# Edge-array loads: row split of each load, division between the two hardware DMA queues, and the semaphore counts they feed

A Trainium2 kernel in raw Bass, reviewed for correctness before it was run.

## The reference

~~~python
import numpy as np
import jax
import jax.numpy as jnp
def _softmax(x, axis=-1):
    return jax.nn.softmax(x, axis=axis)
def _gelu(x):
    return jax.nn.gelu(x, approximate=True)
def _silu(x):
    return jax.nn.silu(x)
def _sigmoid(x):
    return jax.nn.sigmoid(x)
def _layernorm(x, axis=-1, eps=1e-05):
    m = jnp.mean(x, axis=axis, keepdims=True)
    v = jnp.var(x, axis=axis, keepdims=True)
    return (x - m) / jnp.sqrt(v + eps)
def _scatter_add(tgt, idx, src, axis=0):
    return tgt.at[idx].add(src)
def _segment_sum(src, seg, n):
    return jax.ops.segment_sum(src, seg, n)
kernel_name = 'mk_gnn_resnorm_d2_gnn_r32_7043e0'
def setup_inputs(seed: int=0):
    np.random.seed(seed)
    _w = jnp.asarray
    def _rec_inputs():
        import jax
        import jax.numpy as jnp
        _gk = jax.random.key(seed)
        x = -0.0001884 + 1 * jax.random.normal(jax.random.fold_in(_gk, 1), (3125, 256), jnp.float32)
        src = jax.random.randint(jax.random.fold_in(_gk, 2), (50000,), 0, 3125, jnp.int32)
        dst = jnp.minimum((3125 * jax.random.uniform(jax.random.fold_in(_gk, 3), (50000,)) ** 2.0).astype(jnp.int32), 99999)
        _o = jnp.argsort(dst, stable=True)
        src = src[_o]
        dst = dst[_o]
        edge_type_4 = jax.random.randint(jax.random.fold_in(_gk, 13), (50000,), 0, 4, jnp.int32)
        edge_weight = -0.000423496 + 0.100023 * jax.random.normal(jax.random.fold_in(_gk, 14), (50000,), jnp.float32)
        return (x, src, dst, edge_type_4, edge_weight)
    x, src, dst, edge_type_4, edge_weight = _rec_inputs()
    def _L0_gnn_setup():
        import jax, jax.numpy as jnp
        import numpy as np
        BLOCK_DIMS = [8] * 32
        def _mask_indices():
            d = sum(BLOCK_DIMS)
            mask = np.ones((d, d), dtype=np.int8)
            off = 0
            for b in BLOCK_DIMS:
                mask[off:off + b, off:off + b] = 0
                off += b
            rows, cols = np.nonzero(mask)
            return (d, rows.astype(np.int32), cols.astype(np.int32))
        key = jax.random.key(seed)
        k1, k2 = jax.random.split(key)
        d, rows, cols = _mask_indices()
        N = 15625
        X = jax.random.normal(k1, (N, d), dtype=jnp.float32)
        w_est = 0.1 * jax.random.normal(k2, (rows.shape[0],), dtype=jnp.float32)
        return {'X': X, 'w_est': w_est, 'rows': jnp.asarray(rows), 'cols': jnp.asarray(cols)}
    _L0_gnn_all = _L0_gnn_setup()
    _L0_gnn_in = {k: v for k, v in _L0_gnn_all.items() if k in ()}
    del _L0_gnn_all
    def _L1_gnn_setup():
        import jax, jax.numpy as jnp
        import numpy as np
        N_NODES = 50000
        N_EDGES = 25000
        DIM = 256
        DEPTH = 4
        N_REL = 4
        EPS = 1e-05
        def _rgcn_layer(X, W, root, bias, gamma, beta, src, dst, etype, inv_deg):
            h = jnp.einsum('ni,rio->rno', X, W)
            msg = h[etype, src] * inv_deg[:, None]
            agg = jax.ops.segment_sum(msg, dst, num_segments=X.shape[0])
            out = agg + X @ root + bias
            mu = jnp.mean(out, axis=-1, keepdims=True)
            var = jnp.mean(jnp.square(out - mu), axis=-1, keepdims=True)
            out = (out - mu) * jax.lax.rsqrt(var + EPS) * gamma + beta
            out = jax.nn.elu(out)
            return out + X
        key = jax.random.key(seed)
        ks = jax.random.split(key, 8)
        scale = 1.0 / np.sqrt(DIM)
        return {'node_embedding': jax.random.normal(ks[0], (N_NODES, DIM), jnp.float32), 'weights': jax.random.normal(ks[1], (DEPTH, N_REL, DIM, DIM), jnp.float32) * scale, 'roots': jax.random.normal(ks[2], (DEPTH, DIM, DIM), jnp.float32) * scale, 'biases': jax.random.normal(ks[3], (DEPTH, DIM), jnp.float32) * 0.01, 'ln_gamma': jnp.ones((DEPTH, DIM), jnp.float32), 'ln_beta': jnp.zeros((DEPTH, DIM), jnp.float32), 'edge_index': jax.random.randint(ks[4], (2, N_EDGES), 0, N_NODES, jnp.int32), 'edge_type': jax.random.randint(ks[5], (N_EDGES,), 0, N_REL, jnp.int32)}
    _L1_gnn_all = _L1_gnn_setup()
    _L1_gnn_in = {k: v for k, v in _L1_gnn_all.items() if k in ('weights', 'roots', 'biases', 'ln_gamma', 'ln_beta')}
    del _L1_gnn_all
    return {'x': x, 'src': src, 'dst': dst, 'edge_type_4': edge_type_4, 'edge_weight': edge_weight, 'L1_gnn_weights': _L1_gnn_in['weights'], 'L1_gnn_roots': _L1_gnn_in['roots'], 'L1_gnn_biases': _L1_gnn_in['biases'], 'L1_gnn_ln_gamma': _L1_gnn_in['ln_gamma'], 'L1_gnn_ln_beta': _L1_gnn_in['ln_beta']}
def reference(x, src, dst, edge_type_4, edge_weight, L1_gnn_weights, L1_gnn_roots, L1_gnn_biases, L1_gnn_ln_gamma, L1_gnn_ln_beta):
    import jax
    import jax.numpy as jnp
    def _L0_gnn_ref(X, w_est, rows, cols):
        import jax, jax.numpy as jnp
        import numpy as np
        BLOCK_DIMS = [8] * 32
        def _mask_indices():
            d = sum(BLOCK_DIMS)
            mask = np.ones((d, d), dtype=np.int8)
            off = 0
            for b in BLOCK_DIMS:
                mask[off:off + b, off:off + b] = 0
                off += b
            rows, cols = np.nonzero(mask)
            return (d, rows.astype(np.int32), cols.astype(np.int32))
        d = X.shape[1]
        W = jnp.zeros((d, d), dtype=X.dtype).at[rows, cols].set(w_est)
        return X @ W
    def _L1_gnn_ref(node_embedding, weights, roots, biases, ln_gamma, ln_beta, edge_index, edge_type):
        import jax, jax.numpy as jnp
        import numpy as np
        N_NODES = 50000
        N_EDGES = 25000
        DIM = 256
        DEPTH = 4
        N_REL = 4
        EPS = 1e-05
        def _rgcn_layer(X, W, root, bias, gamma, beta, src, dst, etype, inv_deg):
            h = jnp.einsum('ni,rio->rno', X, W)
            msg = h[etype, src] * inv_deg[:, None]
            agg = jax.ops.segment_sum(msg, dst, num_segments=X.shape[0])
            out = agg + X @ root + bias
            mu = jnp.mean(out, axis=-1, keepdims=True)
            var = jnp.mean(jnp.square(out - mu), axis=-1, keepdims=True)
            out = (out - mu) * jax.lax.rsqrt(var + EPS) * gamma + beta
            out = jax.nn.elu(out)
            return out + X
        src, dst = (edge_index[0], edge_index[1])
        cnt = jnp.zeros((node_embedding.shape[0], N_REL), node_embedding.dtype)
        cnt = cnt.at[dst, edge_type].add(1.0)
        inv_deg = 1.0 / jnp.maximum(cnt[dst, edge_type], 1.0)
        X = node_embedding
        for l in range(DEPTH):
            X = _rgcn_layer(X, weights[l], roots[l], biases[l], ln_gamma[l], ln_beta[l], src, dst, edge_type, inv_deg)
        return X
    edge_index = jnp.stack([src, dst])
    x = _layernorm(x + _L0_gnn_ref(x, edge_weight, src, dst), axis=-1)
    x = _layernorm(x + _L1_gnn_ref(x, L1_gnn_weights, L1_gnn_roots, L1_gnn_biases, L1_gnn_ln_gamma, L1_gnn_ln_beta, edge_index, edge_type_4), axis=-1)
    return x
_drawn_inputs = setup_inputs
def setup_inputs(seed=0):
    import zlib
    import numpy as np
    out = dict(_drawn_inputs(seed))
    spreads = {'L1_gnn_ln_gamma': (1.0, 0.2), 'L1_gnn_ln_beta': (0.0, 0.1)}
    factors = {'L1_gnn_biases': 8.0}
    for name, (base, spread) in spreads.items():
        noise = np.random.default_rng([zlib.crc32(name.encode()), seed]).standard_normal(out[name].shape)
        drawn = base * np.exp(spread * noise) if base else spread * noise
        out[name] = jnp.asarray(drawn.astype(out[name].dtype))
    for name, factor in factors.items():
        out[name] = (out[name] * factor).astype(out[name].dtype)
    return out
~~~

## The kernel before

This version passed the check below.

Parts that the change does not touch are left out, as marked.

~~~python
import concourse.bass as bass
from concourse import mybir
from contextlib import ExitStack
F32 = mybir.dt.float32
I32 = mybir.dt.int32
BF16 = mybir.dt.bfloat16
ALU = mybir.AluOpType
ACT = mybir.ActivationFunctionType
AX = mybir.AxisListType
P = 128
N = 3125
D = 256
E = 50000
L = 4
R = 4
NT = -(-N // P)
NP = NT * P
J = 4
GE = J * P
NG = -(-E // GE)
SLOTS = 49
CYC = NG * J // SLOTS
assert CYC * SLOTS == NG * J
KH = D // P
EPS = 1e-5
KEY = 4096
BIAS = SLOTS + J
HS = 32
NH = NP // HS
NB = 5 * D
TB_COLS = 29
NC = NG * J
LEAST = 3
OVER = LEAST * J - 1
T_LO, T_HI, T_SB = 0, 2, 4
T_LM, T_LG, T_LC, T_P, T_TOTAL = 8, 12, 16, 20, 21
T_C, T_E, T_W, T_GB, T_V, T_REL = 24, 56, 88, 120, 152, 184
T_END = T_REL + NG
def program(nc, x, src, dst, etype, eweight, weights, roots, biases, gammas, betas, out):
    h_rows = [nc.dram_tensor(f"h_rows{i}", [NP, R * D], F32, kind="Internal").ap() for i in range(2)]
    x1_rows = nc.dram_tensor("x1_rows", [P, NT * D], F32, kind="Internal").ap()
    ctx = ExitStack()
    with ctx:
        def sb(name, shape, dt=F32):
            return ctx.enter_context(nc.sbuf_tensor(name, shape, dt))
        def pb(name):
            return ctx.enter_context(nc.psum_tensor(name, [P, 512], F32))
        def sem(name):
            return ctx.enter_context(nc.semaphore(name))
        X = sb("X", [P, NT, D])
        XT = sb("XT", [P, KH, NP])
# ... lines 52 to 57 left out
        beta_b = sb("beta_b", [P, L, D])
        nat_dst_i = ringf[0:NG, 0:512].bitcast(I32)
        nat_src_i = ringf[0:NG, 512:1024].bitcast(I32)
        nat_typ_i = ringf[0:NG, 1024:1536].bitcast(I32)
        nat_w = ringf[0:NG, 1536:2048]
        nat_src = ringf[0:NG, 2048:2560]
        nat_typ = ringf[0:NG, 2560:3072]
# ... lines 65 to 73 left out
        OS = ringf[:, 5120:5632].bitcast(BF16).rearrange("p (j n) -> p j n", j=J)
        OD = ringf[:, 5632:6656].bitcast(BF16).rearrange("p (j c n) -> p j c n", j=J, c=4)
# ... lines 76 to 81 left out
        place = sb("place", [P, NG, 2, J])
        S = sb("S", [P, 2 * J, P])
        dst_c = ecol[:, 0, :, :].rearrange("p g j -> p (g j)")
        inv_c = ecol[:, 1, :, :].rearrange("p g j -> p (g j)")
        hot_s = sb("hot_s", [P, 2, J, NH], BF16)
        hot_n = sb("hot_n", [P, 2, J, P], BF16)
        work = sb("work", [P, 8, D])
        xo, z2, z3, y, z, zm, ze, yo = (work[:, i, :] for i in range(8))
        hot_t = work[0:NH, 0:4, :].rearrange("p (b a) d -> p b (a d)", b=2)
        Wm = S[:, J:2 * J, :].rearrange("p (k a) n -> p k (a n)", k=KH)
        dup = sb("dup", [P, J])
        wlast = sb("wlast", [P, 3, J], BF16)
        ident = sb("ident", [P, P])
        ident_h = sb("ident_h", [P, P], BF16)
        ones = sb("ones", [P, P])
        iota = sb("iota", [P, NP])
        tbase = sb("tbase", [P, NT])
        tri = sb("tri", [P, NT])
        grow = sb("grow", [P, NG])
        nxt_i = sb("nxt_i", [NG, 1], I32)
        nxt = sb("nxt", [NG, 1])
        cmp = sb("cmp", [NG, 2, J, NT])
        cmp_g = sb("cmp_g", [NG, 2, NT])
        bad = sb("bad", [NG, 3])
        colv = sb("colv", [NT, 28])
        coli = sb("coli", [NT, 2], I32)
        rowv = sb("rowv", [1, 8])
        roww = sb("roww", [1, NT])
        relr = sb("relr", [1, NG])
        relr2 = sb("relr2", [1, NG])
        zeros = sb("zeros", [P, D], BF16)
        relw = sb("relw", [NT, NG])
        relx = sb("relx", [NT, NG])
        tabf = sb("tabf", [1, T_END])
        tab = sb("tab", [1, T_END], I32)
        cntm = sb("cntm", [NH, P])
        invd = sb("invd", [NH, P])
        looked = S[:, 0:J, :]
        hst = sb("hst", [P, 2, R * D])
        st6 = sb("st6", [P, 6])
        mvx = sb("mvx", [P, NT, 2])
        vex, rvx, rhx, *rsx = (work[:, 4, 32 * i:32 * i + NT] for i in range(7))
        hbx = work[:, 5, 0:NT].bitcast(I32)
        mv = sb("mv", [P, 2])
        veps = sb("veps", [P, 1])
        half_bits = sb("half_bits", [P, 1], I32)
        rs = [sb(f"rs{k}", [P, 1]) for k in range(4)]
        rsv = [sb(f"rsv{k}", [P, 1]) for k in range(3)]
        rsh = [sb(f"rsh{k}", [P, 1]) for k in range(3)]
        accs = [pb(f"acc{i}") for i in range(2)]
        acc = accs[0]
        tr = pb("tr")
        hp = [pb(f"hp{i}") for i in range(2)]
        rowb = pb("rowb")
        pw = ctx.enter_context(nc.psum_tensor("pw", [P, KH, 512], F32))
        hps = ((hp[0][:], hp[1][:]), (pw[:, 0, :], pw[:, 1, :]))
        cnt_ps = acc[0:NH, 0:P]
        names = """ld_nat_a ld_nat_b ld_nxt ld_x ld_w ld_par nat_zero ground made nat_conv nat_join nat_split col_tr col_out
                   tb_cmp tb_cols tb_rows tb_table tab_ready
                   wm_zero key_masked key_row_ready w_split w_src_dist w_src_hot w_ready w_dup w_last w_dst_hot w_hot w_mm w_upd
                   x_tr xT_ready x_mm x_stats x_mv x_newton
                   hot_ready cnt_mm cnt_max inv_ready hot_tr hot_t_ready inv_mm inv_found
                   S_ready agg_mm tiles_landed passed
                   y_ready n_stats n_mv n_newton n_gamma n_beta n_min n_exp n_elu
                   xn_ready xn_tr xnT_ready h_mm h_out h_stored0 h_stored1
                   x1_saved x1_back f_sum f_stats f_mv f_newton f_norm out_stored""".split()
        s = {n: sem(n) for n in names}
        landed = [sem(f"landed{k}") for k in range(SLOTS)]
        block = ctx.enter_context(nc.Block())
        MAXS = NT * NG * L
        MAXV = NT * NC * L
        def entry(eng, col, lo, hi):
            return eng.value_load(tab[0:1, bass.ds(col, 1)], min_val=lo, max_val=hi)
        def tile_bounds(eng, t):
            return entry(eng, t + T_LO, 0, NG - 2), entry(eng, t + T_HI, 2, NG), entry(eng, t + T_SB, 0, MAXS)
        def tile_visits(eng, t):
            return entry(eng, t + T_C, 0, NC - LEAST * J), entry(eng, t + T_E, LEAST * J, NC), entry(eng, t + T_W, 0, MAXV)
        @block.sync
        def _(sp):
            sp.wait_ge(s["nat_zero"], 5)
            full, rest = (NG - 1) * GE, E - (NG - 1) * GE
            for a, b in ((dst, nat_dst_i), (src, nat_src_i), (etype, nat_typ_i), (eweight, nat_w)):
                sp.dma_start(b[0:NG - 1, :], a[0:full].rearrange("(g e) -> g e", e=GE)).then_inc(s["ld_nat_a"], 16)
                sp.dma_start(b[NG - 1:NG, 0:rest], a[full:E].rearrange("(g e) -> g e", e=rest)).then_inc(s["ld_nat_b"], 16)
            sp.dma_start(nxt_i[0:NG - 2, :], dst[GE:full].rearrange("(g e) -> g e", e=GE)[:, 0:1],
                         allow_slow_non_contiguous=True).then_inc(s["ld_nxt"], 16)
            sp.dma_start(nxt_i[NG - 2:NG - 1, :], dst[full:full + 1].rearrange("(g e) -> g e", e=1)).then_inc(s["ld_nxt"], 16)
            sp.dma_start(X[:, 0:NT - 1, :], x[0:(NT - 1) * P, :].rearrange("(t p) d -> p t d", p=P)).then_inc(s["ld_x"], 16)
            sp.dma_start(X[0:N - (NT - 1) * P, NT - 1, :], x[(NT - 1) * P:N, :]).then_inc(s["ld_x"], 16)
            for l in range(L):
                for k in range(KH):
                    for r in range(R):
                        sp.dma_start(wts[:, l, k, r * D:(r + 1) * D], weights[l, r, k * P:(k + 1) * P, :]).then_inc(s["ld_w"], 16)
                    sp.dma_start(wts[:, l, k, R * D:NB], roots[l, k * P:(k + 1) * P, :]).then_inc(s["ld_w"], 16)
            for a, b in ((biases, bias_b), (gammas, gamma_b), (betas, beta_b)):
                sp.dma_start(b[:], a.rearrange("(o l) d -> o l d", o=1).to_broadcast([P, L, D])).then_inc(s["ld_par"], 16)
            sp.wait_ge(s["tab_ready"], 1)
            passes = entry(sp, T_P, 1, NT)
            with sp.Fori(0, L) as l:
                lc = entry(sp, l + T_LC, 0, L * NT * CYC)
                with sp.Fori(0, passes) as p:
                    with sp.Fori(0, CYC) as c:
                        for k in range(SLOTS):
                            sp.wait_ge(landed[k], (lc + p * CYC + c + 1) * 16)
                            sp.sem_inc(s["tiles_landed"], 1)
        @block.gpsimd
        def _(pool):
            pool.memset(nat_dst_i, NP).then_inc(s["nat_zero"], 1)
            pool.memset(nat_src_i, 0).then_inc(s["nat_zero"], 1)
            pool.memset(nat_typ_i, 0).then_inc(s["nat_zero"], 1)
            pool.memset(nat_w, 0.0).then_inc(s["nat_zero"], 1)
            pool.memset(X[:, NT - 1, :], 0.0)
            pool.memset(nxt_i[:], NP).then_inc(s["nat_zero"], 1)
            pool.memset(ident[:], 0.0)
            pool.memset(ones[:], 1.0)
            pool.memset(later, 1.0)
            pool.memset(tri[:], 0.0)
            pool.memset(zeros[:], 0.0)
            pool.memset(ecol[:, :, NG, :], 0.0)
            pool.iota(iota[:], [[1, NP]], base=0, channel_multiplier=0, allow_small_or_imprecise_dtypes=True)
            pool.iota(tbase[:], [[P, NT]], base=0, channel_multiplier=0, allow_small_or_imprecise_dtypes=True)
            pool.iota(grow[:], [[J, NG]], base=0, channel_multiplier=0, allow_small_or_imprecise_dtypes=True).then_inc(s["ground"], 1)
            pool.wait_ge(s["ground"], 1)
            pool.affine_select(out=ident[:], in_=ident[:], compare_op=ALU.not_equal, fill=1.0, base=0,
                               pattern=[[-1, P]], channel_multiplier=1)
            pool.affine_select(out=later, in_=later, compare_op=ALU.is_gt, fill=0.0, base=0,
                               pattern=[[1, GE]], channel_multiplier=-1)
            pool.affine_select(out=tri[:], in_=tri[:], compare_op=ALU.is_ge, fill=1.0, base=0,
                               pattern=[[-1, NT]], channel_multiplier=1).then_inc(s["made"], 1)
            pool.wait_ge(s["w_mm"], 2)
            pool.wait_ge(s["w_ready"], 1)
            passes = entry(pool, T_P, 1, NT)
            def gathers(l, h_gather):
                pool.wait_ge(s["h_stored0"], (l + 1) * (16 * (NT // 2 + 1)))
                pool.wait_ge(s["h_stored1"], (l + 1) * (16 * (NT // 2)))
                pool.sem_inc(s["passed"], 1)
                lm = entry(pool, l + T_LM, 0, MAXV)
                with pool.Fori(0, passes) as p:
                    for g in range(NG):
                        rel = entry(pool, T_REL + g, 1, MAXV)
                        pool.wait_ge(s["agg_mm"], lm + p * NC + rel)
                        pool.sem_inc(s["passed"], 1)
                        for j in range(J):
                            k = (g * J + j) % SLOTS
                            pool.indirect_dma_start(ring[:, k, :], None, h_gather,
                                                    bass.IndirectOffsetOnAxis(ap=idx[:, g * J + j:g * J + j + 1], axis=0)).then_inc(landed[k], 16)
            with pool.Fori(0, L // 2) as two:
                for half in range(2):
                    gathers(two * 2 + half, h_rows[half].rearrange("n (r d) -> (n r) d", r=R))
        @block.tensor
        def _(pe):
            pe.sem_inc(s["agg_mm"], BIAS)
            pe.sem_inc(s["w_src_hot"], J)
            pe.sem_inc(s["w_mm"], 1)
            pe.sem_inc(s["w_upd"], 2)
            for n in ("cnt_mm", "hot_tr", "hot_t_ready", "inv_mm", "inv_found"):
                pe.sem_inc(s[n], 2)
            pe.wait_ge(s["made"], 1)
            pe.wait_ge(s["nat_join"], 4)
            for a, arr in enumerate((nat_dst, nat_src, nat_key, nat_w, nat_idx, nat_hi, nat_lo)):
                bank = (tr, rowb)[a % 2]
                if a >= 2:
                    pe.wait_ge(s["col_out"], a - 1)
                for j in range(J):
# ... lines 246 to 248 left out
            for k in range(2):
                nc.tensor.matmul(acc[0:NT, 8 * k:8 * k + 1], cmp_g[:, k, :], ones[0:NG, 0:1], start=True, stop=True)
            for k in range(2):
                for j in range(J):
                    nc.tensor.matmul(acc[0:NT, 24 + 8 * k:25 + 8 * k], cmp[:, k, j, :], ones[0:NG, 0:1], start=j == 0, stop=j == J - 1)
            nc.tensor.matmul(acc[0:NT, 16:17], ones[0:NG, 0:NT], bad[:, 2:3], start=True, stop=True).then_inc(s["tb_rows"], 1)
            pe.wait_ge(s["tb_cols"], TB_COLS)
            nc.tensor.matmul(acc[0:1, 32:34], colv[:, 6:7], ident[0:NT, 0:2], start=True, stop=True)
            nc.tensor.matmul(acc[0:1, 36:38], colv[:, 8:9], ident[0:NT, 0:2], start=True, stop=True)
            nc.tensor.matmul(acc[0:1, 40:42], colv[:, 9:10], tri[0:NT, 0:2], start=True, stop=False)
            nc.tensor.matmul(acc[0:1, 40:42], colv[:, 10:11], ident[0:NT, 0:2], start=False, stop=True)
            nc.tensor.matmul(acc[0:1, 44:45], colv[0:1, 3:4], ones[0:1, 0:1], start=True, stop=True)
            nc.tensor.matmul(acc[0:1, 48:49], colv[:, 22:23], ones[0:NT, 0:1], start=True, stop=True)
            nc.tensor.matmul(acc[0:1, 64:64 + NT], colv[:, 24:25], ident[0:NT, 0:NT], start=True, stop=True)
            nc.tensor.matmul(acc[0:1, 96:96 + NT], colv[:, 26:27], ident[0:NT, 0:NT], start=True, stop=True)
            nc.tensor.matmul(acc[0:1, 128:128 + NT], colv[:, 22:23], tri[0:NT, :], start=True, stop=True)
            nc.tensor.matmul(acc[0:1, 160:160 + NT], colv[:, 22:23], tri[0:NT, :], start=True, stop=False)
            nc.tensor.matmul(acc[0:1, 160:160 + NT], colv[:, 27:28], ident[0:NT, 0:NT], start=False, stop=True)
            nc.tensor.matmul(acc[0:1, 192:192 + NG], ones[0:NT, 0:1], relx[:], start=True, stop=True).then_inc(s["tb_rows"], 1)
            pe.wait_ge(s["tab_ready"], 1)
            pe.wait_ge(s["w_split"], 5)
            def key_row_out(q):
                pe.wait_ge(s["key_masked"], q + 1)
                nc.tensor.matmul(rowb[:], ones[0:NG, :], key_row, start=True, stop=True).then_inc(s["key_row_ready"], 1)
            for t in range(KH):
                lo_t, end_t, sb_t = tile_bounds(pe, t)
                key_row_out(sb_t + lo_t + t)
                with pe.Fori(lo_t, end_t) as g:
# ... lines 277 to 281 left out
                    for c in range(3):
                        pe.wait_ge(s["w_hot"], w * 3 + (c + 1))
                        for j in range(J):
                            for k in range(KH):
                                rhs = OD[:, j, 0:2, :].rearrange("p c n -> p (c n)") if c == 0 else OD[:, j, c + 1, :]
                                m = nc.tensor.matmul(pw[:, k, 0 if c == 0 else P:2 * P], OS[:, j, k * P:(k + 1) * P], rhs,
                                                     start=j == 0 and c == 0, stop=j == J - 1, skip_group_check=True)
                    m.then_inc(s["w_mm"], 1)
            def columns_of(t):
# ... lines 291 to 327 left out
            pe.wait_ge(s["ld_w"], 16 * L * KH * (R + 1))
            turn(0, 0, first=True)
            for t in range(NT):
                if t + 1 < NT:
                    turn(t + 1, t + 1)
                node_products(t, t, 0, t - 1 if t > 1 else None)
            pe.wait_ge(s["y_ready"], NT)
            nc.tensor.matmul(cnt_ps, zeros[:, 0:NH], zeros[:, 0:P], start=True, stop=True)
            with pe.Fori(0, NG // 2) as two:
                for half in range(2):
                    g = two * 2 + half
                    pe.wait_ge(s["hot_ready"], g + 1)
                    for j in range(J):
                        m = nc.tensor.matmul(cnt_ps, hot_s[:, half, j, :], hot_n[:, half, j, :],
                                             start=False, stop=True, skip_group_check=True)
                    m.then_inc(s["cnt_mm"], 1)
            def turn_hot(g, half):
                pe.wait_ge(s["hot_ready"], g + (NG + 1))
                pe.wait_ge(s["hot_t_ready"], g + 1)
                for j in range(J):
                    m = nc.tensor.transpose((rowb, tr)[half][:].bitcast(BF16)[0:NH, j * P:(j + 1) * P], hot_s[:, half, j, :], ident_h[:])
                m.then_inc(s["hot_tr"], 1)
            def look_up(g, half):
                pe.wait_ge(s["hot_t_ready"], g + 3)
                pe.wait_ge(s["inv_found"], g + 1)
                for j in range(J):
                    m = nc.tensor.matmul(hp[half][:, j * P:(j + 1) * P], hot_t[:, half, j * P:(j + 1) * P], invd[:], start=True, stop=True)
                m.then_inc(s["inv_mm"], 1)
            pe.wait_ge(s["inv_ready"], 1)
            pe.wait_ge(s["xnT_ready"], NT)
            pe.wait_ge(s["h_out"], 2 * NT)
            turn_hot(0, 0)
            with pe.Fori(0, NG // 2 - 1) as two:
                for half in range(2):
                    g = two * 2 + half
                    turn_hot(g + 1, 1 - half)
                    look_up(g, half)
            turn_hot(NG - 1, 1)
            look_up(NG - 2, 0)
            look_up(NG - 1, 1)
            def aggregate(l, t, lm, lg):
                lo_t, end_t, w_t = tile_visits(pe, t)
                gb_t = entry(pe, T_GB + t, 0, MAXV)
                pe.wait_ge(s["y_ready"], l * NT + (NT if t == 0 else t + (NT - 1)))
                for k in range(KH):
                    nc.tensor.matmul(accs[t % 2][:, 0:D], XT[:, k, columns_of(t)],
                                     wts[:, bass.ds(l, 1), k, R * D:NB].rearrange("p a c -> p (a c)"),
                                     start=k == 0, stop=True, skip_group_check=True)
                def four(c, at):
                    for j in range(J):
                        pe.wait_ge(s["S_ready"], lm + w_t + c + (j + 1))
                        pe.wait_ge(s["tiles_landed"], lg + gb_t + c + (j + 1))
                        nc.tensor.matmul(accs[t % 2][:, 0:D], S[:, at * J + j, :],
                                         ring[:, bass.ds((c + j) % SLOTS, 1), :].rearrange("p a d -> p (a d)"),
                                         start=False, stop=True, skip_group_check=True).then_inc(s["agg_mm"], 1)
                for i in range(2):
                    four(lo_t + i * J, i)
                with pe.Fori(lo_t + 2 * J, end_t, J) as c:
                    four(c, 0)
            with pe.Fori(0, L - 1) as l:
                lm = entry(pe, l + T_LM, 0, MAXV)
                lg = entry(pe, l + T_LG, 0, MAXV)
                for t in range(NT):
                    aggregate(l, t, lm, lg)
                    if t > 0:
                        e = l * NT + (t + NT - 1)
                        turn(e, t - 1)
                        node_products(e, t - 1, l + 1, e if t == 1 else e - 1)
                e = l * NT + (2 * NT - 1)
                turn(e, NT - 1)
                node_products(e, NT - 1, l + 1, e - 1)
            lm = entry(pe, T_LM + L - 1, 0, MAXV)
            lg = entry(pe, T_LG + L - 1, 0, MAXV)
            for t in range(NT):
                aggregate(L - 1, t, lm, lg)
        @block.scalar
        def _(act):
            def tile_columns(t):
                return XT[:, :, t * P:(t + 1) * P]
            def transposed(e, t):
                act.wait_ge(s["xn_tr"], e + 1)
                nc.scalar.activation(tile_columns(t), tr[:, 0:D].rearrange("p (k n) -> p k n", k=KH), ACT.Copy).then_inc(s["xnT_ready"], 1)
            def products_out(e, t, layer, stored):
                half = t % 2
                if stored is not None:
                    act.wait_ge(s[f"h_stored{half}"], stored * 16)
                for b in range(2):
                    act.wait_ge(s["h_mm"], e * 2 + (b + 1))
                    nc.scalar.activation(hst[:, half, b * 512:(b + 1) * 512], hps[half][b], ACT.Copy).then_inc(s["h_out"], 1)
                act.wait_ge(s["h_out"], e * 2 + 2)
                act.dma_start(h_rows[layer][t * P:(t + 1) * P, :], hst[:, half, :]).then_inc(s[f"h_stored{half}"], 16)
            def x_transposed(t):
                act.wait_ge(s["x_tr"], t + 1)
                act.sem_inc(s["passed"], 1)
                nc.scalar.activation(tile_columns(t), rowb[:, 0:D].rearrange("p (k n) -> p k n", k=KH), ACT.Copy).then_inc(s["xT_ready"], 1)
            act.wait_ge(s["tab_ready"], 1)
            nc.scalar.activation(hst[:, 0, 0:1], iota[:, 0:1], ACT.Abs)
            for t in range(KH):
                lo_t, end_t, sb_t = tile_bounds(act, t)
                with act.Fori(lo_t, end_t) as g:
                    w = sb_t + g
                    act.wait_ge(s["w_src_hot"], w * J + J)
                    act.sem_inc(s["passed"], 1)
                    for j in range(J):
                        nc.scalar.activation(src_dist[:, j, :], iota[:, 0:D], ACT.Abs, scale=-1.0,
                                             bias=ecol[:, 1, bass.ds(g, 1), j:j + 1].rearrange("p a j -> p (a j)")).then_inc(s["w_src_dist"], 1)
                    act.wait_ge(s["w_mm"], w + 1)
                    for j in range(J):
                        act.wait_ge(s["w_src_dist"], w * J + (j + 1))
                        nc.scalar.activation(OS[:, j, :], src_dist[:, j, :], ACT.Relu, bias=ones[:, 0:1], scale=-1.0).then_inc(s["w_src_hot"], 1)
            for t in range(NT):
                x_transposed(t)
            transposed(0, 0)
            for t in range(NT):
                if t + 1 < NT:
                    transposed(t + 1, t + 1)
                products_out(t, t, 0, t // 2 if t > 1 else None)
            act.wait_ge(s["xn_ready"], NT)
            act.dma_start(x1_rows, X[:].rearrange("p t d -> p (t d)")).then_inc(s["x1_saved"], 16)
            with act.Fori(0, NG // 2) as two:
                for half in range(2):
                    g = two * 2 + half
                    act.wait_ge(s["hot_tr"], g + 3)
                    act.wait_ge(s["inv_mm"], g + 1)
                    nc.scalar.activation(hot_t[:, half, :], (rowb, tr)[half][:].bitcast(BF16)[0:NH, 0:GE], ACT.Copy).then_inc(s["hot_t_ready"], 1)
            def elu_exp(el):
                act.wait_ge(s["n_min"], el + 1)
                nc.scalar.activation(ze, zm, ACT.Exp).then_inc(s["n_exp"], 1)
            for l in range(L - 1):
                for t in range(NT):
                    elu_exp(l * NT + t)
                    transposed(l * NT + (t + NT), t)
                    products_out(l * NT + (t + NT), t, (l + 1) % 2, (l + 1) * (NT // 2 + 1 - t % 2) + t // 2)
            act.wait_ge(s["h_mm"], L * NT * 2)
            act.dma_start(x1.rearrange("p t d -> p (t d)"), x1_rows).then_inc(s["x1_back"], 16)
            def store_out(t):
                act.wait_ge(s["f_norm"], t + 1)
                act.dma_start(out[bass.ds(t * P, P), :], yo).then_inc(s["out_stored"], 16)
            elu_exp((L - 1) * NT)
            with act.Fori(1, NT) as t:
                store_out(t - 1)
                elu_exp((L - 1) * NT + t)
            act.wait_ge(s["f_norm"], NT)
            act.dma_start(out[(NT - 1) * P:N, :], yo[0:N - (NT - 1) * P, :]).then_inc(s["out_stored"], 16)
            act.wait_ge(s["out_stored"], 16 * NT)
        @block.vector
        def _(dve):
            v = nc.vector
            dve.wait_ge(s["ld_nat_a"], 16 * 4)
            dve.wait_ge(s["ld_nat_b"], 16 * 4)
            v.tensor_copy(nat_dst, nat_dst_i)
            v.tensor_copy(nat_src, nat_src_i)
            v.tensor_copy(nat_typ, nat_typ_i).then_inc(s["nat_conv"], 1)
            dve.wait_ge(s["nat_conv"], 1)
            v.scalar_tensor_tensor(out=nat_key, in0=nat_src, scalar=float(KEY), in1=nat_dst, op0=ALU.mult, op1=ALU.add).then_inc(s["nat_join"], 1)
            v.scalar_tensor_tensor(out=nat_idx, in0=nat_src, scalar=float(R), in1=nat_typ, op0=ALU.mult, op1=ALU.add).then_inc(s["nat_join"], 1)
            v.tensor_scalar(nat_hi_i, nat_dst_i, HS.bit_length() - 1, None, ALU.logical_shift_right).then_inc(s["nat_split"], 1)
            v.tensor_scalar(nat_lo_i, nat_dst_i, HS - 1, None, ALU.bitwise_and).then_inc(s["nat_split"], 1)
            dve.wait_ge(s["nat_split"], 2)
            v.tensor_copy(nat_hi, nat_hi_i).then_inc(s["nat_join"], 1)
            v.scalar_tensor_tensor(out=nat_lo, in0=nat_lo_i, scalar=float(R), in1=nat_typ, op0=ALU.mult, op1=ALU.add).then_inc(s["nat_join"], 1)
            dve.wait_ge(s["made"], 1)
            dve.wait_ge(s["ld_nxt"], 32)
            v.tensor_scalar(cmp_g[:, 0, :], tbase[0:NG, :], nat_dst[:, 0:1], float(-P), ALU.subtract, ALU.is_gt)
            v.tensor_scalar(cmp_g[:, 1, :], tbase[0:NG, :], nat_dst[:, GE - 1:GE], 0.0, ALU.subtract, ALU.is_gt)
            for j in range(J):
                m = v.tensor_scalar(cmp[:, 0, j, :], tbase[0:NG, :], nat_dst[:, j * P:j * P + 1], float(-P), ALU.subtract, ALU.is_gt)
            m.then_inc(s["tb_cmp"], 1)
            for j in range(J):
                m = v.tensor_scalar(cmp[:, 1, j, :], tbase[0:NG, :], nat_dst[:, (j + 1) * P - 1:(j + 1) * P], 0.0, ALU.subtract, ALU.is_gt)
            m.then_inc(s["tb_cmp"], 1)
            v.tensor_tensor(junk[0:NG, 0:GE - 1], nat_dst[:, 1:GE], nat_dst[:, 0:GE - 1], ALU.is_lt)
            v.tensor_copy(nxt[:], nxt_i[:]).then_inc(s["tb_cmp"], 1)
            dve.wait_ge(s["tb_cmp"], 3)
            v.tensor_reduce(bad[:, 0:1], junk[0:NG, 0:GE - 1], AX.X, ALU.max).then_inc(s["tb_cmp"], 1)
            v.tensor_tensor(bad[:, 1:2], nxt[:], nat_dst[:, GE - 1:GE], ALU.is_lt).then_inc(s["tb_cmp"], 1)
            dve.wait_ge(s["tb_cmp"], 5)
            v.tensor_tensor(bad[:, 2:3], bad[:, 0:1], bad[:, 1:2], ALU.max).then_inc(s["tb_cmp"], 1)
            dup_at = [sum(GE - k * P for k in range(j)) for j in range(J + 1)]
            def columns(a, out_ap, bank):
                dve.wait_ge(s["col_tr"], a + 1)
                return v.tensor_scalar(out_ap, bank[:].rearrange("p (j g) -> p j g", j=J)[:, :, 0:NG].rearrange("p j g -> p g j"),
                                       0.0, None, ALU.add)
            for a in range(4):
                columns(a, ecol[:, a, 0:NG, :], (tr, rowb)[a % 2]).then_inc(s["col_out"], 1)
            columns(4, idx[:, 0:NG * J].rearrange("p (g j) -> p g j", j=J), tr).then_inc(s["col_out"], 1)
            dve.wait_ge(s["col_out"], 5)
            for a in range(2):
                columns(5 + a, place[:, :, a, :], (rowb, tr)[a]).then_inc(s["col_out"], 1)
            c = lambda n: colv[:, n:n + 1]
            step = [0]
            def col(ins):
                step[0] += 1
                ins.then_inc(s["tb_cols"], 1)
                dve.wait_ge(s["tb_cols"], step[0])
            dve.wait_ge(s["tb_rows"], 1)
            col(v.tensor_scalar(c(3), acc[0:NT, 16:17], 1.0, None, ALU.min))
            col(v.tensor_scalar(c(4), c(3), -1.0, 1.0, ALU.mult, ALU.add))
            col(v.tensor_scalar(c(1), acc[0:NT, 0:1], 1.0, None, ALU.max))
            col(v.tensor_scalar(c(5), c(1), 1.0, None, ALU.subtract))
            col(v.tensor_tensor(c(0), acc[0:NT, 8:9], c(5), ALU.min))
            col(v.tensor_tensor(c(2), c(0), c(4), ALU.mult))
            col(v.tensor_scalar(c(6), c(2), float(NG - 2), None, ALU.min))
            col(v.tensor_tensor(c(7), c(1), c(4), ALU.mult))
            col(v.scalar_tensor_tensor(out=c(11), in0=c(3), scalar=float(NG), in1=c(7), op0=ALU.mult, op1=ALU.add))
            col(v.scalar_tensor_tensor(out=c(8), in0=c(6), scalar=2.0, in1=c(11), op0=ALU.add, op1=ALU.max))
            col(v.tensor_tensor(c(9), c(8), c(6), ALU.subtract))
            col(v.tensor_scalar(c(10), c(6), -1.0, None, ALU.mult))
            col(v.tensor_scalar(c(16), acc[0:NT, 24:25], 1.0, None, ALU.max))
            col(v.tensor_scalar(c(17), c(16), 1.0, None, ALU.subtract))
            col(v.tensor_tensor(c(18), acc[0:NT, 32:33], c(17), ALU.min))
            col(v.tensor_tensor(c(19), c(18), c(4), ALU.mult))
            col(v.tensor_tensor(c(20), c(16), c(19), ALU.subtract))
            col(v.scalar_tensor_tensor(out=c(21), in0=c(3), scalar=float(NC), in1=c(20), op0=ALU.mult, op1=ALU.max))
            col(v.tensor_scalar(coli[:, 0:1], c(21), float(J - 1), None, ALU.add))
            col(v.tensor_scalar(coli[:, 1:2], coli[:, 0:1], J.bit_length() - 1, None, ALU.logical_shift_right))
            col(v.tensor_scalar(c(23), coli[:, 1:2], float(LEAST), None, ALU.max))
            col(v.tensor_scalar(c(22), c(23), float(J), None, ALU.mult))
            col(v.tensor_scalar(c(25), c(22), -1.0, float(NC), ALU.mult, ALU.add))
            col(v.tensor_tensor(c(24), c(19), c(25), ALU.min))
            col(v.tensor_tensor(c(26), c(24), c(22), ALU.add))
            col(v.tensor_scalar(c(27), c(24), -1.0, None, ALU.mult))
            col(v.tensor_scalar(relw[:], grow[0:NT, :], float(J + OVER - SLOTS), None, ALU.add))
            col(v.tensor_scalar(relw[:], relw[:], c(26), c(24), ALU.min, ALU.subtract))
            col(v.tensor_scalar(relx[:], relw[:], 0.0, None, ALU.max))
            assert step[0] == TB_COLS
            r_ = lambda n: rowv[:, n:n + 1]
# ... lines 555 to 588 left out
            w_all = ecol[:, 3, 0:NG, :]
            rest = [a.rearrange("p j n -> p (j n)")[:, 0:NG * J].rearrange("p (g j) -> p g j", j=J) for a in (work[:, 0:2, :], work[:, 2:4, :])]
            v.tensor_copy(wpart[:, :, 0, :], w_all).then_inc(split, 1)
            dve.wait_ge(split, 1)
            v.tensor_tensor(rest[0], w_all, wpart[:, :, 0, :], ALU.subtract).then_inc(split, 1)
            dve.wait_ge(split, 2)
            v.tensor_copy(wpart[:, :, 1, :], rest[0]).then_inc(split, 1)
            dve.wait_ge(split, 3)
            v.tensor_tensor(rest[1], rest[0], wpart[:, :, 1, :], ALU.subtract).then_inc(split, 1)
            dve.wait_ge(split, 4)
            v.tensor_copy(wpart[:, :, 2, :], rest[1]).then_inc(split, 1)
            dve.wait_ge(split, 5)
            def mask_keys(g):
                v.tensor_scalar(key_row, nat_key, ident[0:NG, bass.ds(g, 1)], None, ALU.mult).then_inc(s["key_masked"], 1)
            for t in range(KH):
                lo_t, end_t, sb_t = tile_bounds(dve, t)
                Wt = Wm[:, :, t * P:(t + 1) * P]
                def same_keys(g, w):
                    dve.wait_ge(s["key_row_ready"], w + (t + 1))
                    for j in range(J):
                        v.scalar_tensor_tensor(out=dupw[:, dup_at[j]:dup_at[j + 1]], in0=rowb[:, j * P:GE],
                                               scalar=ecol[:, 2, bass.ds(g, 1), j:j + 1].rearrange("p a j -> p (a j)"),
                                               in1=later[:, 0:GE - j * P], op0=ALU.is_equal, op1=ALU.mult,
                                               accum_out=dup[:, j:j + 1]).then_inc(s["w_dup"], 1)
                    mask_keys(g + 1)
# ... lines 614 to 756 left out
            def weigh_first(t, visits, lm):
                lo_t, end_t, w_t = visits
                weigh(t, lo_t, lm + w_t + lo_t, 0, True)
                weigh(t, lo_t + J, None, 1, False)
            def weigh_rest(t, visits, lm):
                lo_t, end_t, w_t = visits
                with dve.Fori(lo_t + 2 * J, end_t, J) as c:
                    weigh(t, c, lm + w_t + c, 0, True)
            def layer_norm_elu(l, t, steps, out_ap):
                def of(a):
# ... lines 767 to 816 left out
def kernel(x, src, dst, edge_type_4, edge_weight, L1_gnn_weights, L1_gnn_roots, L1_gnn_biases, L1_gnn_ln_gamma, L1_gnn_ln_beta):
# ... lines 818 to 820 left out
    nc = bacc.Bacc("TRN2", target_bir_lowering=False, num_devices=1)
    inputs = {"x": x, "src": src, "dst": dst, "etype": edge_type_4, "eweight": edge_weight, "weights": L1_gnn_weights,
              "roots": L1_gnn_roots, "biases": L1_gnn_biases, "gammas": L1_gnn_ln_gamma, "betas": L1_gnn_ln_beta}
    arrays, aps = {}, []
    for name, a in inputs.items():
        arrays[name] = np.ascontiguousarray(a)
        aps.append(nc.dram_tensor(name, arrays[name].shape, mybir.dt.from_np(arrays[name].dtype), kind="ExternalInput").ap())
    out = nc.dram_tensor("out", (N, D), F32, kind="ExternalOutput").ap()
# ... lines 829 to 832 left out
~~~

## The change

The change speeds up the opening loads of the four edge arrays. The 97 full rows of each array become a block of 96 rows and a single row, because 96 divides evenly over the 16 DMA engines and 97 does not. The sync queue keeps `dst` and `etype`, while the scalar queue, idle at that point, takes `src`, `eweight` and the small `nxt_i` loads. The vector engine's wait is raised to match the extra transfer per array.

~~~diff
--- before.py
+++ after.py
@@ -155,18 +155,19 @@
         def tile_bounds(eng, t):
             return entry(eng, t + T_LO, 0, NG - 2), entry(eng, t + T_HI, 2, NG), entry(eng, t + T_SB, 0, MAXS)
         def tile_visits(eng, t):
             return entry(eng, t + T_C, 0, NC - LEAST * J), entry(eng, t + T_E, LEAST * J, NC), entry(eng, t + T_W, 0, MAXV)
+        even = NG - 2
+        full, rest = (NG - 1) * GE, E - (NG - 1) * GE
+        def edges_in(eng, pairs):
+            for a, b in pairs:
+                eng.dma_start(b[0:even, :], a[0:even * GE].rearrange("(g e) -> g e", e=GE)).then_inc(s["ld_nat_a"], 16)
+                eng.dma_start(b[even:NG - 1, :], a[even * GE:full].rearrange("(g e) -> g e", e=GE)).then_inc(s["ld_nat_b"], 16)
+                eng.dma_start(b[NG - 1:NG, 0:rest], a[full:E].rearrange("(g e) -> g e", e=rest)).then_inc(s["ld_nat_b"], 16)
         @block.sync
         def _(sp):
             sp.wait_ge(s["nat_zero"], 5)
-            full, rest = (NG - 1) * GE, E - (NG - 1) * GE
-            for a, b in ((dst, nat_dst_i), (src, nat_src_i), (etype, nat_typ_i), (eweight, nat_w)):
-                sp.dma_start(b[0:NG - 1, :], a[0:full].rearrange("(g e) -> g e", e=GE)).then_inc(s["ld_nat_a"], 16)
-                sp.dma_start(b[NG - 1:NG, 0:rest], a[full:E].rearrange("(g e) -> g e", e=rest)).then_inc(s["ld_nat_b"], 16)
-            sp.dma_start(nxt_i[0:NG - 2, :], dst[GE:full].rearrange("(g e) -> g e", e=GE)[:, 0:1],
-                         allow_slow_non_contiguous=True).then_inc(s["ld_nxt"], 16)
-            sp.dma_start(nxt_i[NG - 2:NG - 1, :], dst[full:full + 1].rearrange("(g e) -> g e", e=1)).then_inc(s["ld_nxt"], 16)
+            edges_in(sp, ((dst, nat_dst_i), (etype, nat_typ_i)))
             sp.dma_start(X[:, 0:NT - 1, :], x[0:(NT - 1) * P, :].rearrange("(t p) d -> p t d", p=P)).then_inc(s["ld_x"], 16)
             sp.dma_start(X[0:N - (NT - 1) * P, NT - 1, :], x[(NT - 1) * P:N, :]).then_inc(s["ld_x"], 16)
             for l in range(L):
                 for k in range(KH):
@@ -419,8 +420,13 @@
             def x_transposed(t):
                 act.wait_ge(s["x_tr"], t + 1)
                 act.sem_inc(s["passed"], 1)
                 nc.scalar.activation(tile_columns(t), rowb[:, 0:D].rearrange("p (k n) -> p k n", k=KH), ACT.Copy).then_inc(s["xT_ready"], 1)
+            act.wait_ge(s["nat_zero"], 5)
+            edges_in(act, ((src, nat_src_i), (eweight, nat_w)))
+            act.dma_start(nxt_i[0:NG - 2, :], dst[GE:full].rearrange("(g e) -> g e", e=GE)[:, 0:1],
+                          allow_slow_non_contiguous=True).then_inc(s["ld_nxt"], 16)
+            act.dma_start(nxt_i[NG - 2:NG - 1, :], dst[full:full + 1].rearrange("(g e) -> g e", e=1)).then_inc(s["ld_nxt"], 16)
             act.wait_ge(s["tab_ready"], 1)
             nc.scalar.activation(hst[:, 0, 0:1], iota[:, 0:1], ACT.Abs)
             for t in range(KH):
                 lo_t, end_t, sb_t = tile_bounds(act, t)
@@ -473,9 +479,9 @@
         @block.vector
         def _(dve):
             v = nc.vector
             dve.wait_ge(s["ld_nat_a"], 16 * 4)
-            dve.wait_ge(s["ld_nat_b"], 16 * 4)
+            dve.wait_ge(s["ld_nat_b"], 16 * 8)
             v.tensor_copy(nat_dst, nat_dst_i)
             v.tensor_copy(nat_src, nat_src_i)
             v.tensor_copy(nat_typ, nat_typ_i).then_inc(s["nat_conv"], 1)
             dve.wait_ge(s["nat_conv"], 1)
~~~

## The check

The check is the build for the chip, then a run in the instruction-level simulator with its race detector on. The run must end, and the outputs must be finite and agree with the reference within bounds. The ways it can end:

A. it passes
B. a data race: two accesses to the same memory (SBUF, PSUM or DRAM) that nothing orders, a PSUM bank conflict among them
C. a semaphore race: a wait that different increments can meet, or an increment or clear that is not ordered with a wait and can change what the wait sees
D. deadlock or hang: instructions wait on each other for ever, whether the build finds the cycle, the simulator stops, or the run times out
E. NaN or inf turns up in an output or on the way
F. wrong values: finite, but they differ from the reference by more than the check allows
G. a read of memory that was never written or still holds another tile's data, or an access out of bounds
H. the build refuses the kernel: no space, an operand or instruction that the hardware rules do not allow, or a check of the builder such as low-precision accumulation
I. the chip stops the program with an error

## The review, before the run

**Constants and ranges.** `NG` is 98 and `GE` is 512, so `even` is 96, `full` is 97 × 512 = 49664 and `rest` is 50000 − 49664 = 336. The three pieces of each array are:
- rows 0–95 from elements 0–49151;
- row 96 from 49152–49663;
- row 97, columns 0–335, from 49664–49999.

They neither overlap nor leave a gap. Every source has as many elements as its destination: 96×512, 1×512 and 1×336. Columns 336–511 of row 97 keep the memset padding, as before.

**Scope.** `edges_in` reads `even`, `full`, `rest` and `s` from `program`. The list `rest = [a.rearrange(...)` in the vector block is local to that function and does not rebind the outer name. The moved `nxt_i` lines in the scalar block use the outer `full`.

**Counts.** Each call pair gives one `ld_nat_a` and two `ld_nat_b` increments of 16.
- With two arrays on each queue, `ld_nat_a` ends at 4 × 16 = 64, against `wait_ge(s["ld_nat_a"], 16 * 4)`.
- `ld_nat_b` ends at 8 × 16 = 128, against `wait_ge(s["ld_nat_b"], 16 * 8)`.
- `ld_nxt` still gets two increments, against 32.

None of these loads sits in a loop on the device, so no trip count multiplies them.

**Shared semaphores across two queues.** This place deserves the least trust. `ld_nat_a` and `ld_nat_b` now rise from SP and ACT transfers in any order. The Trainium skill's DMA page warns that a partial count on a shared semaphore does not say which transfer landed. Here the only visible waits are for the final totals, 64 and 128. No subset of transfers can reach them, and no later increment exists that could substitute. The order of arrival does not matter.

**Memset before load.** The pool memsets `nat_dst_i`, `nat_src_i`, `nat_typ_i`, `nat_w` and `nxt_i`, each adding one to `nat_zero`. The scalar block waits `act.wait_ge(s["nat_zero"], 5)` before its first transfer, and SP keeps its own wait. The value 5 is the total and is never cleared, so two waiters are harmless. The `X` loads stay on SP behind the same wait.

**Load before use.** DVE takes both totals before the first `tensor_copy(nat_dst, nat_dst_i)`. PE reads `nat_w` only after `wait_ge(s["nat_join"], 4)`, and all four `nat_join` increments come from DVE instructions behind those waits. `nxt_i` is read after `dve.wait_ge(s["ld_nxt"], 32)`. Later reuse of the ring by gathers lies behind `w_mm` and `w_ready`, which follow the same chain as before.

**DRAM.** Both queues read `dst`, SP for the rows and ACT for `nxt_i`. Two reads do not conflict.

**Deadlock.** ACT now waits first for `nat_zero`, which depends only on pool memsets that wait for nothing. It then issues its transfers and reaches `wait_ge(s["tab_ready"], 1)`. DVE needs the ACT transfers before it can build the table, and they are issued ahead of that wait. Had they been placed after it, a cycle would exist; they are not.

**Build rules.** Plain copies without cast or transpose are legal from ACT, and this block already used `act.dma_start`. The strided `nxt_i` load keeps `allow_slow_non_contiguous=True`, with 96 short runs. By the skill's rule for how many engines a transfer uses, 97 rows ran on one engine and 96 run on 16, which affects only speed. No buffer or semaphore is added.

**PSUM and numerics.** No PSUM access or arithmetic changes. Every array receives the same bytes in the same places.

Chances: A 94%, B 1%, C 2%, D 1%, E 0.3%, F 0.5%, G 0.4%, H 0.6%, I 0.2%.

Forecast: A.

## The result

The version passed the check. It also gave the right result on a Trainium2 chip.

## Which parts matter

Each of these was run through the same check:

- the change without its part at lines 162 to 168 (from `full, rest = (NG - 1) * GE, E - (NG - 1) * GE`) of the kernel before: failed with a data race ("RaceCondition: Single-core race (core 0) / WRITE(ring) without proper synchronization with prior op WRITE(ring) that updates ld_nat_a to 32, but this WRITE only waited on ld_nat_a >= 0. Both are SDMA packets (numbered per (queue, engine) ring, over the whole run, in the order their producers registered them): prior is packets on HWDGE queue of Activation (qActDynamicHW) engines 0,1,2,3,4,5,6,7,8,9,10,11,12,13,14,15 (#0 on engine 0); current is packets on HWDGE queue of SP (qSPDynamicHW) engines 0 (#2 on engine 0): different DMA queues, and nothing but a ")
- the change without its part at lines 423 to 423 (from `act.wait_ge(s["tab_ready"], 1)`) of the kernel before: deadlocked ("DeadlockException: Deadlock detected! / simulate(): machine quiescent with 41 timeline(s) still parked — deadlock: /   core 0 I-106: parked on SemWait { wait: SyncWait { sync_type: semaphore, id: 118, ant_name: Some("tab_ready"), wait_mode: sem_ge_imm, wait_value: Some(1), wait_reg: None }, receive_overhead_ns: 0 }")

## Why

The change moves half of the edge loads to a second queue. The risks are two writers of one array, semaphores fed from two queues, and a new wait order in the scalar block.

**One writer per byte.** SP now loads `dst` and `etype` (`edges_in(sp, ((dst, nat_dst_i), (etype, nat_typ_i)))`). ACT loads `src`, `eweight` and `nxt_i`. Inside `edges_in` the rows split 0–95, 96 and 97, from elements 0–49151, 49152–49663 and 49664–49999. No byte of the five destinations is loaded twice.

The run without the SP part bears on this point. There SP keeps its old loads of all four arrays while ACT also loads `src` and `eweight`. The check failed with a data race on `WRITE(ring)`, one side on the Activation queue and the other on the SP queue. The `nat_*` arrays are slices of `ringf`. Nothing in the text orders the two queues, so what keeps these writes from racing in the change is that their destinations do not overlap.

**Memset before load.** Both blocks wait for `nat_zero` at 5, which is the number of increments the pool gives, one each for the memsets of `nat_dst_i`, `nat_src_i`, `nat_typ_i`, `nat_w` and `nxt_i`. ACT's own line, `act.wait_ge(s["nat_zero"], 5)`, is needed because SP's wait holds back only SP. Leaving it out would let ACT's loads race the memsets; not run.

**Counts.** `ld_nat_a` receives 4 × 16 = 64, and `ld_nat_b` receives 8 × 16 = 128. DVE waits for exactly 64 and 128, and `ld_nxt` still reaches its 32. The Trainium skill's DMA page says that a partial count on a shared semaphore does not tell which transfer landed. These waits ask for the whole total, so the order in which the two queues finish does not matter.

The small slip here would have been to leave `16 * 4` on `ld_nat_b`. Some of the eight transfers could then fill the count while others were in flight, and DVE could read rows not yet loaded; not run.

**Wait order in ACT.** In code order, DVE's first waits are on `ld_nat_a` and `ld_nat_b`. ACT issues its transfers and only then reaches `act.wait_ge(s["tab_ready"], 1)`.

In the run without the ACT part, SP's share alone brings `ld_nat_a` to 32 and `ld_nat_b` to 64. DVE needs 64 and 128, so it stops at its first wait and the table is not built. The run deadlocked, and the one wait that the message prints is for `tab_ready`. Placing the ACT loads after the `tab_ready` wait would stop DVE at the same wait, then in a cycle: ACT would wait for the table and DVE for ACT's loads; not run.

**What stays unsettled.** The statement that sets `tab_ready` is not printed. That DVE leads to it is inferred from DVE's opening waits and from the deadlock. The message prints one of 41 parked timelines, so DVE's stopping place comes from the counts. No run shows what the new row split saves in time. The race message names 16 engines for the prior Activation write and engine 0 alone for the SP write. That agrees with the page's divisor rule for 96 and 97 rows. The Activation write is #0 on its queue's engine 0 and updates `ld_nat_a`, so it is ACT's first load, `src` rows 0–95; the SP write, #2 on engine 0, fits the 97-row `src` load if each transfer registers one packet there.

## On a chip

The version also gave the right result on a Trainium2 chip, so the new loads work there at least in that run. A simulator pass alone leaves open the real order in which transfers from the two queues land; the Trainium skill's DMA page says only the full count proves that data has landed, and the code waits for the full totals. Nothing shown measures the speed on the chip.

## The review in hindsight

The review forecast A and was right. The step that decided it was the pair of totals, 64 and 128, set against waits for exactly those values, with the remark that "No subset of transfers can reach them". Its deadlock paragraph placed the ACT transfers ahead of the `tab_ready` wait and named the cycle that the other order would make. The run without the ACT part fits its statement that DVE needs those transfers.

Its check of overlap covered the three row pieces inside one array ("They neither overlap nor leave a gap"). It did not spell out that the two queues load different arrays, which is what the run without the SP part tests. The paragraph under The change lists the division, and the code shows it in the two `edges_in` calls, so the gap did not affect the forecast.

## What to carry to other kernels

When loads move from one DMA queue to another, check that the old queue has given up every destination the new one writes; the run that kept both sets of loads ended in a data race. Recount each completion semaphore over all queues and, where its transfers are in flight together, make the consumer wait for the whole total, because a partial count on a shared semaphore then does not say which transfer landed. Check too that the engine issuing the moved loads issues them before any wait that depends on them.
